# Reordering of weight splitting, seeding and normalisation steps in the scalar and vector streams of the two-layer routed adapter kernel

A Trainium2 kernel in raw Bass, reviewed for correctness before it was run.

## The reference

~~~python
import numpy as np
import jax
import jax.numpy as jnp
def _softmax(x, axis=-1):
    return jax.nn.softmax(x, axis=axis)
def _gelu(x):
    return jax.nn.gelu(x, approximate=True)
def _silu(x):
    return jax.nn.silu(x)
def _sigmoid(x):
    return jax.nn.sigmoid(x)
def _layernorm(x, axis=-1, eps=1e-05):
    m = jnp.mean(x, axis=axis, keepdims=True)
    v = jnp.var(x, axis=axis, keepdims=True)
    return (x - m) / jnp.sqrt(v + eps)
def _scatter_add(tgt, idx, src, axis=0):
    return tgt.at[idx].add(src)
def _segment_sum(src, seg, n):
    return jax.ops.segment_sum(src, seg, n)
kernel_name = 'mk_cond_seq_d2_seqx_r2_ed7e4c'
def setup_inputs(seed: int=0):
    np.random.seed(seed)
    _w = jnp.asarray
    def _rec_inputs():
        import jax
        import jax.numpy as jnp
        _rk = jax.random.key(seed)
        x = -1.528e-05 + 0.9999 * jax.random.normal(jax.random.fold_in(_rk, 1), (128, 128, 1024), jnp.float32)
        _lenS = 128 - jax.random.randint(jax.random.fold_in(_rk, 7), (128,), 0, max(1, 128 // 4) + 1, jnp.int32)
        _lenS2 = 128 - jax.random.randint(jax.random.fold_in(_rk, 8), (128,), 0, max(1, 128 // 4) + 1, jnp.int32)
        itok_B_1_2 = jax.random.randint(jax.random.fold_in(_rk, 11), (128,), 1, 3, jnp.int32)
        return (x, itok_B_1_2)
    x, itok_B_1_2 = _rec_inputs()
    def _L0_cond_setup():
        import jax, jax.numpy as jnp
        import numpy as np
        H = 1024
        K = 512
        R = 3
        B = 8
        S = 1024
        LN_EPS = 1e-05
        key = jax.random.key(seed)
        ks = jax.random.split(key, 8)
        sd_d = 1.0 / np.sqrt(H)
        sd_u = 1.0 / np.sqrt(K)
        return {'role': jax.random.randint(ks[0], (B,), 0, R), 'hidden_states': jax.random.normal(ks[1], (B, S, H), dtype=jnp.float32), 'W_down': jax.random.uniform(ks[2], (R, H, K), jnp.float32, -sd_d, sd_d), 'b_down': jax.random.uniform(ks[3], (R, K), jnp.float32, -sd_d, sd_d), 'W_up': jax.random.uniform(ks[4], (R, K, H), jnp.float32, -sd_u, sd_u), 'b_up': jax.random.uniform(ks[5], (R, H), jnp.float32, -sd_u, sd_u), 'gamma': jnp.ones((R, H), jnp.float32), 'beta': jnp.zeros((R, H), jnp.float32)}
    _L0_cond_all = _L0_cond_setup()
    _L0_cond_in = {k: v for k, v in _L0_cond_all.items() if k in ('W_down', 'b_down', 'W_up', 'b_up', 'gamma', 'beta')}
    del _L0_cond_all
    def _L1_cond_setup():
        import jax, jax.numpy as jnp
        import numpy as np
        B, S, H = (8, 1024, 1024)
        BN = 512
        E = 3
        LN_EPS = 1e-05
        key = jax.random.key(seed)
        ks = jax.random.split(key, 8)
        stream = jax.random.randint(ks[0], (B,), 0, E, dtype=jnp.int32)
        hidden_states = jax.random.normal(ks[1], (B, S, H), dtype=jnp.float32)
        W_down = jax.random.normal(ks[2], (E, H, BN), dtype=jnp.float32) * 0.02
        b_down = jnp.zeros((E, BN), dtype=jnp.float32)
        W_up = jax.random.normal(ks[3], (E, BN, H), dtype=jnp.float32) * 0.02
        b_up = jnp.zeros((E, H), dtype=jnp.float32)
        ln_w = jnp.ones((E, H), dtype=jnp.float32)
        ln_b = jnp.zeros((E, H), dtype=jnp.float32)
        return {'stream': stream, 'hidden_states': hidden_states, 'W_down': W_down, 'b_down': b_down, 'W_up': W_up, 'b_up': b_up, 'ln_w': ln_w, 'ln_b': ln_b}
    _L1_cond_all = _L1_cond_setup()
    _L1_cond_in = {k: v for k, v in _L1_cond_all.items() if k in ('W_down', 'b_down', 'W_up', 'b_up', 'ln_w', 'ln_b')}
    del _L1_cond_all
    return {'x': x, 'itok_B_1_2': itok_B_1_2, 'L0_cond_W_down': _L0_cond_in['W_down'], 'L0_cond_b_down': _L0_cond_in['b_down'], 'L0_cond_W_up': _L0_cond_in['W_up'], 'L0_cond_b_up': _L0_cond_in['b_up'], 'L0_cond_gamma': _L0_cond_in['gamma'], 'L0_cond_beta': _L0_cond_in['beta'], 'L1_cond_W_down': _L1_cond_in['W_down'], 'L1_cond_b_down': _L1_cond_in['b_down'], 'L1_cond_W_up': _L1_cond_in['W_up'], 'L1_cond_b_up': _L1_cond_in['b_up'], 'L1_cond_ln_w': _L1_cond_in['ln_w'], 'L1_cond_ln_b': _L1_cond_in['ln_b']}
def reference(x, itok_B_1_2, L0_cond_W_down, L0_cond_b_down, L0_cond_W_up, L0_cond_b_up, L0_cond_gamma, L0_cond_beta, L1_cond_W_down, L1_cond_b_down, L1_cond_W_up, L1_cond_b_up, L1_cond_ln_w, L1_cond_ln_b):
    import jax
    import jax.numpy as jnp
    def _L0_cond_ref(role, hidden_states, W_down, b_down, W_up, b_up, gamma, beta):
        import jax, jax.numpy as jnp
        import numpy as np
        H = 1024
        K = 512
        R = 3
        B = 8
        S = 1024
        LN_EPS = 1e-05
        h = jnp.einsum('bsh,bhk->bsk', hidden_states, W_down[role]) + b_down[role][:, None, :]
        h = jax.nn.gelu(h, approximate=False)
        u = jnp.einsum('bsk,bkh->bsh', h, W_up[role]) + b_up[role][:, None, :]
        y = hidden_states + u
        mean = jnp.mean(y, axis=-1, keepdims=True)
        var = jnp.mean(jnp.square(y - mean), axis=-1, keepdims=True)
        yn = (y - mean) * jax.lax.rsqrt(var + LN_EPS)
        return yn * gamma[role][:, None, :] + beta[role][:, None, :]
    def _L1_cond_ref(stream, hidden_states, W_down, b_down, W_up, b_up, ln_w, ln_b):
        import jax, jax.numpy as jnp
        import numpy as np
        B, S, H = (8, 1024, 1024)
        BN = 512
        E = 3
        LN_EPS = 1e-05
        Wd = W_down[stream]
        bd = b_down[stream]
        Wu = W_up[stream]
        bu = b_up[stream]
        g = ln_w[stream]
        b = ln_b[stream]
        residual = hidden_states
        h = jnp.einsum('bsh,bhk->bsk', hidden_states, Wd) + bd[:, None, :]
        h = jax.nn.gelu(h, approximate=False)
        h = jnp.einsum('bsk,bkh->bsh', h, Wu) + bu[:, None, :]
        h = residual + h
        mean = jnp.mean(h, axis=-1, keepdims=True)
        var = jnp.mean(jnp.square(h - mean), axis=-1, keepdims=True)
        h = (h - mean) * jax.lax.rsqrt(var + LN_EPS)
        return h * g[:, None, :] + b[:, None, :]
    x = _L0_cond_ref(itok_B_1_2, x, L0_cond_W_down, L0_cond_b_down, L0_cond_W_up, L0_cond_b_up, L0_cond_gamma, L0_cond_beta)
    x = _L1_cond_ref(itok_B_1_2, x, L1_cond_W_down, L1_cond_b_down, L1_cond_W_up, L1_cond_b_up, L1_cond_ln_w, L1_cond_ln_b)
    return x
_drawn_inputs = setup_inputs
def setup_inputs(seed=0):
    import zlib
    import numpy as np
    out = dict(_drawn_inputs(seed))
    spreads = {'L0_cond_gamma': (1.0, 0.2),
     'L0_cond_beta': (0.0, 0.1),
     'L1_cond_b_down': (0.0, 0.308),
     'L1_cond_b_up': (0.0, 0.1),
     'L1_cond_ln_w': (1.0, 0.2),
     'L1_cond_ln_b': (0.0, 0.1)}
    factors = {'L0_cond_b_down': 8.0}
    for name, (base, spread) in spreads.items():
        noise = np.random.default_rng([zlib.crc32(name.encode()), seed]).standard_normal(out[name].shape)
        drawn = base * np.exp(spread * noise) if base else spread * noise
        out[name] = jnp.asarray(drawn.astype(out[name].dtype))
    for name, factor in factors.items():
        out[name] = (out[name] * factor).astype(out[name].dtype)
    return out
~~~

## The kernel before

This version passed the check below.

~~~python
import concourse.bass as bass
import numpy as np
from concourse import mybir
from contextlib import ExitStack
NB = 128
H = 1024
K = 512
NP = NB // 2 + 1
NSLOT = 2 * NP
NPH = 2 * NP
XB = 6
M = 6
EPS = 1e-5
class Pair:
    def __init__(self, c, j=None):
        self.c, self.j = c, j
    def __add__(self, d):
        return Pair(self.c + d, self.j)
    def exists(self):
        return self.j is not None or 0 <= self.c < NPH
    def first(self):
        return self.j is None and self.c == 0
    def layer(self):
        return int(self.c >= NP)
    def times(self, per, plus=0):
        n = per * self.c + plus
        return n if self.j is None else self.j * (per * M) + n
    def slot(self, e):
        return 2 * (self.c % (XB // 2)) + e
    def lap(self, n):
        k = self.c // n + 1
        return k if self.j is None else self.j * (M // n) + k
def routed_adapters(nc, x, xB, itok, Wd, bd, Wu, bu, ga, be, out):
    fp32 = mybir.dt.float32
    fp32r = mybir.dt.float32r
    i32 = mybir.dt.int32
    ALU = mybir.AluOpType
    ACT = mybir.ActivationFunctionType
    ctx = ExitStack()
    with ctx:
        def sb(name, shape, dt=fp32):
            return ctx.enter_context(nc.sbuf_tensor(name, shape, dt))
        def pb(name, shape):
            return ctx.enter_context(nc.psum_tensor(name, shape, fp32))
        def sem(name):
            return ctx.enter_context(nc.semaphore(name))
        wdh = sb("wdh", [128, 8, K], fp32r)
        wdl = sb("wdl", [128, 8, K], fp32r)
        wuh = sb("wuh", [128, 7, 2, K], fp32r)
        wul = sb("wul", [128, 7, 2, K], fp32r)
        rwd = sb("rwd", [128, 8, K])
        rwu = sb("rwu", [128, 2, 2, 2, K])
        twu = sb("twu", [128, 2, 2, K])
        cbd = sb("cbd", [128, K])
        cbu = sb("cbu", [128, H])
        cgb = sb("cgb", [128, 2, H])
        xt = sb("xt", [128, XB, H])
        xq = sb("xq", [128, 2, 4, 256])
        xh = sb("xh", [128, 2, H], fp32r)
        xl = sb("xl", [128, 2, H], fp32r)
        hg = sb("hg", [128, 2, K])
        hq = sb("hq", [128, 2, 4, 128])
        hT = sb("hT", [128, 2, K])
        cs = sb("cs", [128, 4, 256])
        hh = sb("hh", [128, 7, 256], fp32r)
        hl = sb("hl", [128, 7, 256], fp32r)
        ys = sb("ys", [128, 2, 4])
        nmean = sb("nmean", [128, 4])
        ssq = sb("ssq", [128, 2, 2, 2])
        var = sb("var", [128, 4])
        rstd = sb("rstd", [128, 4])
        mhalf = sb("mhalf", [128, 1])
        rooth = sb("rooth", [128, 1])
        jf = sb("jf", [128, 1])
        ct = sb("ct", [128, 8])
        ci = sb("ci", [128, 2], i32)
        c_ord = sb("c_ord", [1, NSLOT], i32)
        c_q = sb("c_q", [1, NPH], i32)
        c_new = sb("c_new", [1, NPH], i32)
        rf, tf, kf = (xt[:, 0, (NB + 1) * n:(NB + 1) * (n + 1)] for n in range(3))
        less, z0, z1 = (xt[:, 1, NB * n:NB * (n + 1)] for n in range(3))
        m0, m1, oneh = (xt[:, 2, NSLOT * n:NSLOT * (n + 1)] for n in range(3))
        pD = [pb("pD0", [128, K]), pb("pD1", [128, K])]
        bX = [pb("bX0", [128, K]), pb("bX1", [128, K])]
        bZ = pb("bZ", [128, K])
        xT = pb("xT", [128, H])
        pC = pb("pC", [128, K])
        junk = pC
        zero = xt[:, 3, :]
        it = xt[:, 4, 0:NB + 1].bitcast(i32)
        io = xt[:, 5, 0:NSLOT + 1].bitcast(i32)
        htok = nc.dram_tensor("htok", [2, 128, K], fp32).ap()
        mid = nc.dram_tensor("mid", [NSLOT, 128, H], fp32).ap()
        s_it, s_io, s_id, s_p, s_oh, s_pc, s_ctl = (sem(n) for n in (
            "s_it", "s_io", "s_id", "s_p", "s_oh", "s_pc", "s_ctl"))
        s_rd = [sem(f"s_rd{k}") for k in range(2)]
        s_ru = sem("s_ru")
        f_rd = sem("f_rd")
        f_ru = sem("f_ru")
        s_bd = sem("s_bd")
        s_bu = sem("s_bu")
        s_gb = sem("s_gb")
        s_bz = sem("s_bz")
        s_cb = sem("s_cb")
        s_cg = sem("s_cg")
        s_seen = sem("s_seen")
        s_alone = sem("s_alone")
        s_zero = sem("s_zero")
        s_bits = sem("s_bits")
        s_wdh = sem("s_wdh")
        s_wdl = sem("s_wdl")
        s_wd = [sem(f"s_wd{k}") for k in range(2)]
        s_wuh = sem("s_wuh")
        s_wul = sem("s_wul")
        s_wu = [sem(f"s_wu{k}") for k in range(3)]
        s_sub = sem("s_sub")
        s_xq = [sem(f"s_xq{k}") for k in range(2)]
        s_x = [sem(f"s_x{k}") for k in range(XB)]
        s_st = [sem(f"s_st{k}") for k in range(XB)]
        s_T = sem("s_T")
        s_xh = sem("s_xh")
        s_xl = sem("s_xl")
        s_sd = sem("s_sd")
        s_Da = sem("s_Da")
        s_Db = sem("s_Db")
        s_hg = sem("s_hg")
        s_hs = [sem(f"s_hs{k}") for k in range(2)]
        s_hq = [sem(f"s_hq{k}") for k in range(2)]
        s_H = sem("s_H")
        s_S = sem("s_S")
        s_hh = sem("s_hh")
        s_hl = sem("s_hl")
        s_sx = sem("s_sx")
        s_sz = sem("s_sz")
        s_P = sem("s_P")
        s_v = sem("s_v")
        s_nm = sem("s_nm")
        s_sq = sem("s_sq")
        s_var = sem("s_var")
        s_rs = sem("s_rs")
        s_n = sem("s_n")
        s_z = sem("s_z")
        s_o = sem("s_o")
        def count(eng, s, p, per, plus):
            if p.exists():
                eng.wait_ge(s, p.times(per, plus))
        def steps(eng, body, low, high, ahead):
            for first in (6, NP + 5):
                for c in range(low, first):
                    body(Pair(c))
                turns = (first // NP * NP + NP - ahead - first) // M
                with eng.Fori(0, turns) as j:
                    for m in range(M):
                        body(Pair(first + m, j))
                low = first + M * turns
            for c in range(low, high):
                body(Pair(c))
        def halves(begin, end):
            def body(i):
                end(i + -1)
                begin(i)
            return body
        def plain_steps(eng, body, low, high):
            for c in range(low, M):
                body(Pair(c))
            turns = (NPH - M) // M
            with eng.Fori(0, turns) as j:
                for m in range(M):
                    body(Pair(M + m, j))
            for c in range(M + M * turns, high):
                body(Pair(c))
        def blocks_landed(eng, p, e):
            if p.layer() == 0:
                eng.wait_ge(s_xq[e], p.times(16, 16))
            else:
                eng.wait_ge(s_xq[e], p.times(64, 64 - 48 * NP))
        def turned(eng, p, e):
            eng.wait_ge(s_T, p.times(2, e + 1 - 2 * NP))
        def new_phase(eng, p):
            return eng.value_load(c_new[0:1, bass.ds(p.times(1), 1)], min_val=0, max_val=1)
        def when_new(eng, p, do):
            if p.first():
                do(p)
            elif p.exists():
                with eng.If(new_phase(eng, p) == 1):
                    do(p)
        class Phases:
            def __init__(self, eng, name):
                self.eng = eng
                self.reg = eng.alloc_register(name)
                eng.reg_mov(self.reg, 0)
            def next(self):
                before = self.eng.snap(self.reg)
                self.eng.reg_add(self.reg, self.reg, 1)
                return before
        b11, b12, b21, b22 = (rwu[:, g, :, n, :] for g in range(2) for n in range(2))
        t2, t4 = (twu[:, n, :, :] for n in range(2))
        block = ctx.enter_context(nc.Block())
        @block.sync
        def _(eng):
            eng.dma_start(it[:, 0:NB], itok.rearrange("(a n) -> a n", a=1).broadcast_to([128, NB])).then_inc(s_it, 16)
            eng.dma_start(it[:, NB:NB + 1], itok.rearrange("(n a) -> n a", a=1)).then_inc(s_it, 16)
            eng.wait_ge(s_ctl, 1)
            pd = Phases(eng, "sp_pd")
            pu = Phases(eng, "sp_pu")
            def adapter(p):
                return bass.ds(eng.value_load(c_q[0:1, bass.ds(p.times(1), 1)], min_val=0, max_val=5), 1)
            def item(p, e):
                s = p.times(2, e - 2 * NP * p.layer())
                return eng.value_load(c_ord[0:1, bass.ds(s, 1)], min_val=0, max_val=NB - 1)
            def down_weights(p):
                row, c = adapter(p), pd.next()
                eng.wait_ge(f_rd, c + 1)
                for h in range(2):
                    for a in range(4):
                        r = 256 * a + 128 * h
                        eng.dma_start(rwd[32 * a:32 * a + 32, 4 * h:4 * h + 4, :],
                                      Wd[row, r:r + 128, :].rearrange("a (k i) n -> (a i) k n", i=32))\
                           .then_inc(s_rd[h], 16)
                count(eng, s_sd, p + -1, 2, 2)
                eng.dma_start(cbd[:, :], bd[row, :].broadcast_to([128, K])).then_inc(s_bd, 16)
            def up_biases(p):
                row = adapter(p)
                count(eng, s_sx, p + -1, 1, 1)
                eng.dma_start(cbu[:, :], bu[row, :].broadcast_to([128, H])).then_inc(s_bu, 16)
            def gains(p):
                row = adapter(p)
                count(eng, s_o, p + -1, 2, 2)
                eng.dma_start(cgb[:, 0, :], ga[row, :].broadcast_to([128, H])).then_inc(s_gb, 16)
                eng.dma_start(cgb[:, 1, :], be[row, :].broadcast_to([128, H])).then_inc(s_gb, 16)
            def up_weights(p):
                row, c = adapter(p), pu.next()
                eng.wait_ge(f_ru, c + 1)
                for g in range(2):
                    for a in range(4):
                        r = 128 * a + 64 * g
                        eng.dma_start(rwu[32 * a:32 * a + 32, g, :, :, :].rearrange("p c n k -> p c (n k)"),
                                      Wu[row, r:r + 64, :].rearrange("a (k i) n -> (a i) k n", i=32)).then_inc(s_ru, 16)
            def load_blocks(p, e):
                if not p.exists():
                    return
                if p.layer() == 0:
                    o = item(p, e)
                    count(eng, s_xl, p + -1, 2, e + 1)
                    eng.dma_start(xq[:, e, :, :].rearrange("p b n -> p (b n)"),
                                  xB[bass.ds(o, 1), :, :].rearrange("a p n -> (a p) n")).then_inc(s_xq[e], 16)
                else:
                    o = p.times(2, e - 2 * NP)
                    if (p + -1).layer() == 0:
                        count(eng, s_xl, p + -1, 2, e + 1)
                    else:
                        turned(eng, p + -1, e)
                    for a in range(4):
                        eng.dma_start(xq[32 * a:32 * a + 32, e, :, :],
                                      mid[bass.ds(o, 1), :, 256 * a:256 * a + 256]
                                      .rearrange("a (b j) n -> (a j) b n", j=32)).then_inc(s_xq[e], 16)
            def load_rows(p, e):
                if p.exists():
                    k = p.slot(e)
                    o = item(p, e) if p.layer() == 0 else p.times(2, e - 2 * NP)
                    if (p + -3).exists():
                        eng.wait_ge(s_st[k], (p + -3).lap(3) * 16)
                    eng.dma_start(xt[:, k, :], (x if p.layer() == 0 else mid)[bass.ds(o, 1), :, :]
                                  .rearrange("a p n -> (a p) n")).then_inc(s_x[k], 16)
            def store(p, e):
                if p.exists():
                    k = p.slot(e)
                    o = p.times(2, e) if p.layer() == 0 else item(p, e)
                    if p.layer() == 1 and e == 1:
                        eng.wait_ge(s_st[p.slot(0)], p.lap(3) * 16)
                        eng.sem_inc(s_alone, 1)
                    if p.layer() == 1 and e == 0 and p.j is None and p.c == NPH - 1:
                        eng.wait_ge(s_st[(p + -1).slot(1)], (p + -1).lap(3) * 16)
                    count(eng, s_o, p, 2, e + 1)
                    eng.dma_start((mid if p.layer() == 0 else out)[bass.ds(o, 1), :, :].rearrange("a p n -> (a p) n"),
                                  xt[:, k, :]).then_inc(s_st[k], 16)
            def store_h(p, e):
                if p.exists():
                    if (p + -1).exists():
                        eng.wait_ge(s_hq[e], (p + -1).times(64, 64))
                        eng.sem_inc(s_alone, 1)
                    count(eng, s_hg, p, 2, e + 1)
                    eng.dma_start(htok[e, :, :], hg[:, e, :]).then_inc(s_hs[e], 16)
            def load_h(p, e):
                if p.exists():
                    count(eng, s_H, p + -1, 2, e + 1)
                    eng.sem_inc(s_alone, 1)
                    eng.wait_ge(s_hs[e], p.times(16, 16))
                    for a in range(4):
                        eng.dma_start(hq[32 * a:32 * a + 32, e, :, :],
                                      htok[e, :, 128 * a:128 * a + 128].rearrange("(b j) n -> j b n", j=32))\
                           .then_inc(s_hq[e], 16)
            load_blocks(Pair(0), 0)
            down_weights(Pair(0))
            def step(i):
                u, v, w, z = i + -3, i + -1, i + -2, i + -4
                load_h(v, 0)
                store_h(v, 1)
                load_blocks(i + 1, 1)
                load_h(v, 1)
                if not (i + 1).first():
                    when_new(eng, i + 1, down_weights)
                load_rows(w, 0)
                load_rows(w, 1)
                if not v.first():
                    when_new(eng, v, up_weights)
                store(z, 0)
                store_h(i, 0)
                load_blocks(i + 2, 0)
                store(z, 1)
                when_new(eng, u, gains)
                if (i + 1).first():
                    up_weights(i + 1)
                    up_biases(i + 1)
                if not v.first():
                    when_new(eng, v, up_biases)
            steps(eng, step, -1, NPH + 4, 2)
            for k in range(XB):
                p = Pair(NPH - 3 + k // 2)
                eng.wait_ge(s_st[p.slot(k % 2)], p.lap(3) * 16)
        @block.gpsimd
        def _(eng):
            eng.iota(io[:, 0:NSLOT], pattern=[[1, NSLOT]], base=0, channel_multiplier=0).then_inc(s_io, 1)
            eng.iota(io[:, NSLOT:NSLOT + 1], pattern=[[1, 1]], base=0, channel_multiplier=1).then_inc(s_io, 1)
            eng.memset(mhalf[:, :], -0.5).then_inc(s_id, 1)
            eng.memset(rooth[:, :], float(H) ** 0.5).then_inc(s_id, 1)
            eng.memset(zero[:, :], 0.0).then_inc(s_zero, 1)
            eng.wait_ge(s_id, 2)
            eng.wait_ge(s_ctl, 1)
            pg = Phases(eng, "pl_gb")
            def take_gb(p):
                eng.wait_ge(s_gb, pg.next() * 32 + 32)
                eng.sem_inc(s_seen, 1)
            def norm(p):
                if p.exists():
                    n = 2 * (p.c % 2)
                    count(eng, s_var, p, 1, 1)
                    eng.tensor_tensor(rstd[:, n:n + 2], var[:, n:n + 2], mhalf[:, 0:1].broadcast_to([128, 2]), ALU.pow)\
                       .then_inc(s_rs, 1)
                    count(eng, s_rs, p, 2, 1)
                    eng.tensor_tensor(rstd[:, n:n + 2], rstd[:, n:n + 2], rooth[:, 0:1].broadcast_to([128, 2]), ALU.mult)\
                       .then_inc(s_rs, 1)
            def shift(p, e):
                if p.exists():
                    k = p.slot(e)
                    count(eng, s_z, p, 2, e + 1)
                    eng.tensor_tensor(xt[:, k, :], xt[:, k, :], cgb[:, 1, :], ALU.add).then_inc(s_o, 1)
            def sums(p):
                if p.exists():
                    a1, a2 = hT[:, 0, 0:256], hT[:, 0, 256:512]
                    b1, b2 = hT[:, 1, 0:256], hT[:, 1, 256:512]
                    count(eng, s_hl, p + -1, 4, 3)
                    count(eng, s_H, p, 2, 2)
                    eng.tensor_tensor(cs[:, 0, :], b1, b2, ALU.add).then_inc(s_S, 1)
                    count(eng, s_S, p, 4, 1)
                    eng.tensor_tensor(cs[:, 1, :], cs[:, 0, :], a1, ALU.subtract).then_inc(s_S, 1)
                    eng.tensor_tensor(cs[:, 2, :], a1, b1, ALU.subtract).then_inc(s_S, 1)
                    count(eng, s_S, p, 4, 2)
                    eng.tensor_tensor(cs[:, 3, :], a2, cs[:, 1, :], ALU.subtract).then_inc(s_S, 1)
            def step(i):
                w, z = i + -2, i + -4
                sums(w)
                if z.exists():
                    when_new(eng, z, take_gb)
                    eng.sem_inc(s_cg, 1)
                norm(z)
                shift(z, 0)
                shift(z, 1)
            plain_steps(eng, step, 0, NPH + 4)
        @block.tensor
        def _(eng):
            eng.wait_ge(s_oh, 2)
            eng.matmul(pC[0:1, 0:NSLOT], jf[:, :], oneh[:, :], start=True, stop=True)
            eng.matmul(pC[0:1, NSLOT:2 * NSLOT], rf[:, NB:NB + 1], oneh[:, :], start=False, stop=True,
                       skip_group_check=True).then_inc(s_pc, 1)
            eng.wait_ge(s_zero, 1)
            for bank in pD + bX:
                eng.matmul(bank[:, :], zero[:, 0:128], zero[:, 0:K], start=True, stop=True)
            eng.matmul(bZ[:, :], zero[:, 0:128], zero[:, 0:K], start=True, stop=True).then_inc(s_bits, 1)
            def down(i, e, q):
                if i.exists():
                    if q == 0:
                        count(eng, s_xl, i, 2, e + 1)
                        count(eng, s_sd, i, 2, e + 1)
                    if e == 0 and q % 2 == 0:
                        count(eng, s_wd[q // 2], i, 1, 1)
                    for k in (2 * q, 2 * q + 1):
                        for n, (a, w) in enumerate(((xh, wdh), (xh, wdl), (xl, wdh))):
                            last = eng.matmul(pD[e][:, :], a[:, e, 128 * k:128 * k + 128], w[:, k, :],
                                              start=False, stop=(k == 7 and n == 2), skip_group_check=True)
                    if e == 1:
                        last.then_inc(s_Db, 1)
                    elif q == 3:
                        last.then_inc(s_Da, 1)
            def product(u, n, left, bank, start=False):
                if u.exists():
                    count(eng, s_wu[min(n // 2, 2)], u, 1, 1)
                    for c in range(2):
                        for m, (a, w) in enumerate(((hh, wuh), (hh, wul), (hl, wuh))):
                            last = eng.matmul(bank[:, :], a[:, left, 128 * c:128 * c + 128], w[:, n, c, :],
                                              start=(start and c == 0 and m == 0), stop=(c == 1 and m == 2),
                                              skip_group_check=True)
                    last.then_inc(s_P, 1)
            def step(i):
                u = i + -3
                X = bX[u.c % 2]
                count(eng, s_hl, u, 4, 1)
                count(eng, s_sx, u, 1, 1)
                product(u, 0, 0, X)
                down(i, 0, 0)
                count(eng, s_hl, u, 4, 2)
                count(eng, s_sz, u, 1, 1)
                product(u, 1, 1, bZ)
                down(i, 0, 1)
                count(eng, s_v, u, 7, 1)
                product(u, 2, 2, X)
                down(i, 0, 2)
                count(eng, s_hl, u, 4, 3)
                count(eng, s_v, u, 7, 2)
                product(u, 3, 4, bZ)
                down(i, 0, 3)
                count(eng, s_v, u, 7, 3)
                product(u, 4, 3, X)
                down(i, 1, 0)
                count(eng, s_hl, u, 4, 4)
                count(eng, s_v, u, 7, 4)
                product(u, 5, 5, bZ, True)
                down(i, 1, 1)
                count(eng, s_v, u, 7, 5)
                product(u, 6, 6, X)
                down(i, 1, 2)
                down(i, 1, 3)
            plain_steps(eng, step, 0, NPH + 3)
        @block.scalar
        def _(eng):
            eng.wait_ge(s_ctl, 1)
            pd = [Phases(eng, f"ac_pd{g}") for g in range(2)]
            pg = [Phases(eng, f"ac_pu{g}") for g in range(3)]
            def high_wd(p, c, q):
                count(eng, s_Db, p + -1, 4, q + 1)
                eng.wait_ge(s_rd[q // 2], c * 64 + 64)
                eng.activation(wdh[:, 2 * q:2 * q + 2, :], rwd[:, 2 * q:2 * q + 2, :], ACT.Copy).then_inc(s_wdh, 1)
            def take_wd_0(p):
                c = pd[0].next()
                high_wd(p, c, 0)
                high_wd(p, c, 1)
                eng.wait_ge(s_bd, c * 16 + 16)
                eng.sem_inc(s_seen, 1)
            def take_wd_1(p):
                c = pd[1].next()
                high_wd(p, c, 2)
                high_wd(p, c, 3)
            def high_wu(n, block):
                eng.activation(wuh[:, n, :, :], block, ACT.Copy).then_inc(s_wuh, 1)
            def take_wu_0(p):
                c = pg[0].next()
                count(eng, s_P, p + -1, 7, 2)
                eng.wait_ge(s_ru, c * 128 + 128)
                high_wu(0, b11)
                eng.wait_ge(s_sub, c * 4 + 1)
                high_wu(1, b12)
            def take_wu_1(p):
                c = pg[1].next()
                count(eng, s_P, p + -1, 7, 4)
                eng.wait_ge(s_sub, c * 4 + 2)
                high_wu(2, t2)
                high_wu(3, b22)
            def take_wu_2(p):
                c = pg[2].next()
                eng.wait_ge(s_sub, c * 4 + 4)
                count(eng, s_P, p + -1, 7, 7)
                high_wu(4, b11)
                high_wu(5, b21)
                high_wu(6, t4)
            def high_x(p, e):
                if p.exists():
                    if p.layer() == 0:
                        blocks_landed(eng, p, e)
                        src = xq[:, e, :, :].rearrange("p b n -> p (b n)")
                    else:
                        turned(eng, p, e)
                        src = xT[:, :]
                    if e == 0:
                        count(eng, s_Da, p + -1, 1, 1)
                    else:
                        count(eng, s_Db, p + -1, 4, 4)
                    eng.activation(xh[:, e, :], src, ACT.Copy).then_inc(s_xh, 1)
            def gelu(p, e):
                if p.exists():
                    if e == 0:
                        count(eng, s_Da, p, 1, 1)
                    else:
                        count(eng, s_Db, p, 4, 4)
                    if (p + -1).exists():
                        eng.wait_ge(s_hs[e], (p + -1).times(16, 16))
                    eng.activation(hg[:, e, :], pD[e][:, :], ACT.Gelu).then_inc(s_hg, 1)
            def seed_d(p, e):
                if p.exists():
                    count(eng, s_hg, p + -1, 2, e + 1)
                    eng.activation(pD[e][:, :], cbd[:, :], ACT.Copy).then_inc(s_sd, 1)
            def seed_x(p):
                if p.exists():
                    count(eng, s_v, p + -2, 7, 7)
                    eng.activation(bX[p.c % 2][:, :], cbu[:, 0:K], ACT.Copy).then_inc(s_sx, 1)
            def seed_z(p):
                if p.exists():
                    count(eng, s_cb, p, 1, 1)
                    count(eng, s_v, p + -1, 7, 6)
                    eng.activation(bZ[:, :], cbu[:, K:H], ACT.Copy).then_inc(s_sz, 1)
            def high_h(w, g):
                u = w + -1
                if w.exists():
                    count(eng, s_P, u, 7, 2 * g + 1)
                    if g == 0:
                        count(eng, s_H, w, 2, 1)
                        dst, src = hh[:, 0, :], hT[:, 0, 0:256]
                    elif g == 3:
                        count(eng, s_H, w, 2, 2)
                        dst, src = hh[:, 5:7, :], hT[:, :, 256:512]
                    else:
                        count(eng, s_S, w, 4, 2 * g)
                        dst, src = hh[:, 2 * g - 1:2 * g + 1, :], cs[:, 2 * g - 2:2 * g, :]
                    eng.activation(dst, src, ACT.Copy).then_inc(s_hh, 1)
            def square(u, e, m):
                if u.exists():
                    b = u.c % 2
                    n = 2 * b + e
                    k = 2 * e + m
                    if m == 0:
                        count(eng, s_nm, u, 2, e + 1)
                    count(eng, s_sq, u, 4, k)
                    eng.activation(junk[:, :], xt[:, u.slot(e), K * m:K * m + K], ACT.Square, bias=nmean[:, n:n + 1],
                                   accum_out=ssq[:, b, m, e:e + 1]).then_inc(s_sq, 1)
            def normal(p, e):
                if p.exists():
                    n, k = 2 * (p.c % 2) + e, p.slot(e)
                    count(eng, s_rs, p, 2, 2)
                    count(eng, s_n, p, 2, e + 1)
                    eng.activation(xt[:, k, :], xt[:, k, :], ACT.Copy, scale=rstd[:, n:n + 1]).then_inc(s_z, 1)
            eng.wait_ge(s_bits, 1)
            def begin(i):
                high_x(i, 1)
                gelu(i + -1, 1)
                seed_d(i, 1)
                high_h(i + -2, 0)
                when_new(eng, i + -3, take_wu_2)
                when_new(eng, i, take_wd_1)
            def end(i):
                u, w = i + -3, i + -2
                high_h(w, 1)
                when_new(eng, w, take_wu_0)
                normal(u + -1, 0)
                high_x(i + 1, 0)
                gelu(i, 0)
                high_h(w, 2)
                normal(u + -1, 1)
                seed_z(w)
                seed_x(w)
                when_new(eng, i + 1, take_wd_0)
                seed_d(i + 1, 0)
                when_new(eng, w, take_wu_1)
                square(u, 0, 0)
                square(u, 0, 1)
                high_h(w, 3)
                square(u, 1, 0)
                square(u, 1, 1)
            steps(eng, halves(begin, end), -1, NPH + 5, 0)
        @block.vector
        def _(eng):
            chain = [0]
            def link(ins):
                chain[0] += 1
                ins.then_inc(s_p, 1)
                eng.wait_ge(s_p, chain[0])
            n0, n1, par0, par1, own, pos, edge = (ct[:, n:n + 1] for n in range(7))
            eng.wait_ge(s_it, 32)
            eng.wait_ge(s_io, 2)
            eng.tensor_copy(jf[:, :], io[:, NSLOT:NSLOT + 1]).then_inc(s_oh, 1)
            link(eng.tensor_scalar(tf[:, :], it[:, :], 0.0, 3.0, ALU.is_lt, ALU.mult))
            link(eng.tensor_tensor(tf[:, :], tf[:, :], it[:, :], ALU.add))
            link(eng.tensor_scalar(rf[:, :], tf[:, :], 0.0, 2.0, ALU.max, ALU.min))
            eng.tensor_scalar(z0[:, :], rf[:, 0:NB], 0.0, None, ALU.is_equal).then_inc(s_p, 1)
            eng.tensor_scalar(z1[:, :], rf[:, 0:NB], 1.0, None, ALU.is_equal).then_inc(s_p, 1)
            eng.scalar_tensor_tensor(out=kf[:, 0:NB], in0=rf[:, 0:NB], scalar=float(NB), in1=io[:, 0:NB],
                                     op0=ALU.mult, op1=ALU.add).then_inc(s_p, 1)
            chain[0] += 3
            link(eng.scalar_tensor_tensor(out=own, in0=rf[:, NB:NB + 1], scalar=float(NB),
                                          in1=io[:, NSLOT:NSLOT + 1], op0=ALU.mult, op1=ALU.add))
            eng.reduce_sum(n0, z0[:, :], mybir.AxisListType.X).then_inc(s_p, 1)
            eng.reduce_sum(n1, z1[:, :], mybir.AxisListType.X).then_inc(s_p, 1)
            chain[0] += 2
            link(eng.tensor_scalar(less[:, :], kf[:, 0:NB], own, None, ALU.is_lt))
            eng.tensor_copy(ci[:, :], ct[:, 0:2]).then_inc(s_p, 1)
            chain[0] += 1
            link(eng.reduce_sum(pos, less[:, :], mybir.AxisListType.X))
            link(eng.tensor_scalar(ci[:, :], ci[:, :], 1, None, ALU.bitwise_and))
            link(eng.tensor_copy(ct[:, 2:4], ci[:, :]))
            eng.tensor_scalar(m0[:, :], io[:, 0:NSLOT], n0, par0, ALU.is_ge, ALU.mult).then_inc(s_p, 1)
            chain[0] += 1
            link(eng.tensor_scalar(edge, n1, n0, par0, ALU.add, ALU.add))
            eng.tensor_tensor(m0[:, :], io[:, 0:NSLOT], m0[:, :], ALU.subtract).then_inc(s_p, 1)
            chain[0] += 1
            link(eng.tensor_scalar(m1[:, :], io[:, 0:NSLOT], edge, par1, ALU.is_ge, ALU.mult))
            link(eng.tensor_tensor(m0[:, :], m0[:, :], m1[:, :], ALU.subtract))
            eng.tensor_scalar(oneh[:, :], m0[:, :], float(NB - 1), pos, ALU.min, ALU.is_equal).then_inc(s_oh, 1)
            eng.wait_ge(s_pc, 1)
            heads = pC[0:1, NSLOT:2 * NSLOT].rearrange("p (n two) -> p n two", two=2)[:, :, 0]
            eng.tensor_copy(c_ord[:, :], pC[0:1, 0:NSLOT])
            eng.tensor_copy(c_q[:, 0:NP], heads)
            eng.memset(c_new[:, 0:1], 1)
            link(eng.tensor_scalar(c_q[:, NP:NPH], heads, 3.0, None, ALU.add))
            eng.tensor_tensor(c_new[:, 1:NPH], c_q[:, 1:NPH], c_q[:, 0:NPH - 1], ALU.not_equal).then_inc(s_ctl, 1)
            eng.sem_inc(f_rd, 1)
            eng.sem_inc(f_ru, 1)
            eng.wait_ge(s_ctl, 1)
            pd = [Phases(eng, f"ve_pd{g}") for g in range(2)]
            pt = Phases(eng, "ve_pt")
            pg = [Phases(eng, f"ve_pu{g}") for g in range(3)]
            def low_wd(c, q):
                eng.wait_ge(s_wdh, c * 4 + (q + 1))
                s = slice(2 * q, 2 * q + 2)
                eng.tensor_tensor(wdl[:, s, :], rwd[:, s, :], wdh[:, s, :].bitcast(fp32), ALU.subtract)\
                   .then_inc(s_wdl, 1)
            def take_wd_0(p):
                c = pd[0].next()
                low_wd(c, 0)
                low_wd(c, 1)
                eng.wait_ge(s_wdl, c * 4 + 2)
                eng.sem_inc(s_seen, 1)
            def take_wd_1(p):
                c = pd[1].next()
                low_wd(c, 2)
                low_wd(c, 3)
                eng.wait_ge(s_wdl, c * 4 + 4)
                eng.sem_inc(f_rd, 1)
            def low_wu(c, n, block):
                eng.wait_ge(s_wuh, c + (n + 1))
                eng.tensor_tensor(wul[:, n, :, :], block, wuh[:, n, :, :].bitcast(fp32), ALU.subtract)\
                   .then_inc(s_wul, 1)
            def factors(p):
                c = pt.next()
                eng.wait_ge(s_ru, c * 128 + 128)
                eng.tensor_tensor(b12, b12, b11, ALU.subtract).then_inc(s_sub, 1)
                eng.wait_ge(s_sub, c * 4 + 1)
                eng.tensor_tensor(t2, b22, b12, ALU.subtract).then_inc(s_sub, 1)
                eng.wait_ge(s_sub, c * 4 + 2)
                eng.sem_inc(s_seen, 1)
            def take_wu_0(p):
                c = pg[0].next()
                low_wu(c * 7, 0, b11)
                low_wu(c * 7, 1, b12)
                eng.wait_ge(s_bu, c * 16 + 16)
                eng.tensor_tensor(cbu[:, K:H], cbu[:, K:H], cbu[:, 0:K], ALU.subtract).then_inc(s_bz, 1)
                eng.wait_ge(s_wul, c * 7 + 2)
                eng.sem_inc(s_seen, 1)
                eng.wait_ge(s_bz, c + 1)
                eng.sem_inc(s_seen, 1)
            def take_wu_1(p):
                c = pg[1].next()
                low_wu(c * 7, 2, t2)
                low_wu(c * 7, 3, b22)
                eng.tensor_tensor(t4, b21, t2, ALU.subtract).then_inc(s_sub, 1)
                eng.wait_ge(s_wul, c * 7 + 1)
                eng.tensor_tensor(b11, t2, b11, ALU.subtract).then_inc(s_sub, 1)
                eng.wait_ge(s_wul, c * 7 + 4)
                eng.sem_inc(s_seen, 1)
            def take_wu_2(p):
                c = pg[2].next()
                low_wu(c * 7, 4, b11)
                low_wu(c * 7, 5, b21)
                low_wu(c * 7, 6, t4)
                eng.wait_ge(s_wul, c * 7 + 7)
                eng.sem_inc(f_ru, 1)
            def ready(p, s):
                if p.exists():
                    eng.sem_inc(s, 1)
            def transpose_x(p, e):
                if p.exists() and p.layer() == 1:
                    blocks_landed(eng, p, e)
                    if e == 0:
                        count(eng, s_xl, p + -1, 2, 2)
                    else:
                        count(eng, s_xl, p, 2, 1)
                    eng.transpose(xT[:, :].rearrange("p (k b j) -> p k b j", b=4, j=32),
                                  xq[:, e, :, :].rearrange("p b (k i) -> p k b i", i=32)).then_inc(s_T, 1)
            def low_x(p, e):
                if p.exists():
                    src = xT[:, :] if p.layer() == 1 else xq[:, e, :, :].rearrange("p b n -> p (b n)")
                    count(eng, s_xh, p, 2, e + 1)
                    eng.tensor_tensor(xl[:, e, :], src, xh[:, e, :].bitcast(fp32), ALU.subtract).then_inc(s_xl, 1)
            def transpose_h(p, e):
                if p.exists():
                    eng.wait_ge(s_hq[e], p.times(64, 64))
                    count(eng, s_S, p + -1, 4, 4)
                    count(eng, s_hl, p + -1, 4, 4)
                    eng.transpose(hT[:, e, :].rearrange("p (k b j) -> p k b j", b=4, j=32),
                                  hq[:, e, :, :].rearrange("p b (k i) -> p k b i", i=32)).then_inc(s_H, 1)
            def low_h(w, g):
                if w.exists():
                    if g == 0:
                        blocks, src = hl[:, 0, :], hT[:, 0, 0:256]
                        high = hh[:, 0, :]
                    elif g == 3:
                        blocks, src, high = hl[:, 5:7, :], hT[:, :, 256:512], hh[:, 5:7, :]
                    else:
                        n = 2 * g - 1
                        blocks, high = hl[:, n:n + 2, :], hh[:, n:n + 2, :]
                        src = cs[:, n - 1:n + 1, :]
                    count(eng, s_hh, w, 4, g + 1)
                    eng.tensor_tensor(blocks, src, high.bitcast(fp32), ALU.subtract).then_inc(s_hl, 1)
            def half(u, e, n):
                return xt[:, u.slot(e), K * n:K * n + K]
            def onto(u, n, bank, e, m):
                if u.exists():
                    if n < 3:
                        eng.wait_ge(s_x[u.slot(e)], u.lap(3) * 16)
                    count(eng, s_P, u, 7, n)
                    eng.tensor_tensor(half(u, e, m), bank[:, :], half(u, e, m), ALU.add).then_inc(s_v, 1)
            def last_onto(u, n, bank, e, m, after):
                if u.exists():
                    b = u.c % 2
                    if after is not None:
                        count(eng, s_v, u, 7, after)
                    count(eng, s_P, u, 7, n)
                    eng.scalar_tensor_tensor(out=half(u, e, m), in0=bank[:, :], scalar=1.0, in1=half(u, e, m),
                                             op0=ALU.mult, op1=ALU.add,
                                             accum_out=ys[:, b, 2 * e + m:2 * e + m + 1]).then_inc(s_v, 1)
            def mean(u, e, n):
                if u.exists():
                    b = u.c % 2
                    count(eng, s_v, u, 7, n)
                    eng.tensor_scalar(nmean[:, 2 * b + e:2 * b + e + 1], ys[:, b, 2 * e:2 * e + 1],
                                      ys[:, b, 2 * e + 1:2 * e + 2], -1.0 / H, ALU.add, ALU.mult).then_inc(s_nm, 1)
            def variance(u):
                if u.exists():
                    b = u.c % 2
                    count(eng, s_sq, u, 4, 4)
                    eng.scalar_tensor_tensor(out=var[:, 2 * b:2 * b + 2], in0=ssq[:, b, 0, :], scalar=H * EPS,
                                             in1=ssq[:, b, 1, :], op0=ALU.add, op1=ALU.add).then_inc(s_var, 1)
            def scale(u, e):
                if u.exists():
                    n, k = 2 * (u.c % 2) + e, u.slot(e)
                    count(eng, s_sq, u, 4, 2 * e + 2)
                    count(eng, s_cg, u, 1, 1)
                    eng.scalar_tensor_tensor(out=xt[:, k, :], in0=xt[:, k, :], scalar=nmean[:, n:n + 1],
                                             in1=cgb[:, 0, :], op0=ALU.add, op1=ALU.mult).then_inc(s_n, 1)
            def begin(i):
                u, w = i + -3, i + -2
                transpose_h(w, 0)
                transpose_h(w, 1)
                onto(u, 1, bX[u.c % 2], 0, 0)
                low_x(i, 1)
                onto(u, 2, bZ, 1, 1)
                when_new(eng, u, take_wu_2)
                ready(u, s_wu[2])
                when_new(eng, i, take_wd_1)
                ready(i, s_wd[1])
                low_h(w, 0)
                when_new(eng, w, factors)
            def end(i):
                u, w = i + -3, i + -2
                X = bX[u.c % 2]
                onto(u, 3, X, 0, 1)
                variance(u + -1)
                scale(u + -1, 0)
                transpose_x(i + 1, 0)
                low_h(w, 1)
                when_new(eng, w, take_wu_0)
                ready(w, s_wu[0])
                ready(w, s_cb)
                last_onto(u, 4, bZ, 0, 1, 3)
                scale(u + -1, 1)
                last_onto(u, 5, X, 1, 1, 2)
                low_x(i + 1, 0)
                last_onto(u, 6, bZ, 0, 0, 1)
                mean(u, 0, 6)
                when_new(eng, i + 1, take_wd_0)
                ready(i + 1, s_wd[0])
                transpose_x(i + 1, 1)
                low_h(w, 2)
                when_new(eng, w, take_wu_1)
                ready(w, s_wu[1])
                last_onto(u, 7, X, 1, 0, None)
                mean(u, 1, 7)
                low_h(w, 3)
            steps(eng, halves(begin, end), -1, NPH + 5, 0)
_OUT = ((NB, 128, H), "float32")
def kernel(x, itok_B_1_2, L0_cond_W_down, L0_cond_b_down, L0_cond_W_up, L0_cond_b_up, L0_cond_gamma, L0_cond_beta,
           L1_cond_W_down, L1_cond_b_down, L1_cond_W_up, L1_cond_b_up, L1_cond_ln_w, L1_cond_ln_b):
    import concourse.bacc as bacc
    from concourse.bass_utils import run_bass_kernel_spmd
    given = {
        "x": x,
        "xB": np.asarray(x).reshape(NB, 128, 4, 8, 32).transpose(0, 2, 4, 3, 1).reshape(NB, 128, H),
        "itok": itok_B_1_2,
        "Wd": np.concatenate([L0_cond_W_down, L1_cond_W_down]),
        "bd": np.concatenate([L0_cond_b_down, L1_cond_b_down]),
        "Wu": np.concatenate([L0_cond_W_up, L1_cond_W_up]),
        "bu": np.concatenate([L0_cond_b_up, L1_cond_b_up]),
        "ga": np.concatenate([L0_cond_gamma, L1_cond_ln_w]),
        "be": np.concatenate([L0_cond_beta, L1_cond_ln_b]),
    }
    nc = bacc.Bacc("TRN2", target_bir_lowering=False, num_devices=1, dynamic_dma_scratch_size=512)
    arrays, args = {}, []
    for name, a in given.items():
        a = np.ascontiguousarray(a)
        arrays[f"in_{name}"] = a
        args.append(nc.dram_tensor(f"in_{name}", a.shape, mybir.dt.from_np(a.dtype), kind="ExternalInput").ap())
    out = nc.dram_tensor("out_0", _OUT[0], mybir.dt.from_np(np.dtype(_OUT[1])), kind="ExternalOutput").ap()
    routed_adapters(nc, *args, out)
    r = run_bass_kernel_spmd(nc, [arrays], core_ids=[0])
    return r.results[0]["out_0"]
~~~

## The change

The change feeds the tensor engine's down projection earlier at a change of adapter. The second half of the down weights is split at the head of `begin` on the scalar engine, and before `low_x(i, 1)` on the vector engine. In `end`, the first half and `seed_d` move ahead of the second normalisation and the PSUM seeds. `seed_x` now runs before `seed_z`, since its bank frees earlier, and `low_h(w, 0)` no longer stands behind `take_wu_2`. The arithmetic is meant to stay the same.

~~~diff
--- before.py
+++ after.py
@@ -538,27 +538,27 @@
                     count(eng, s_n, p, 2, e + 1)
                     eng.activation(xt[:, k, :], xt[:, k, :], ACT.Copy, scale=rstd[:, n:n + 1]).then_inc(s_z, 1)
             eng.wait_ge(s_bits, 1)
             def begin(i):
+                when_new(eng, i, take_wd_1)
                 high_x(i, 1)
                 gelu(i + -1, 1)
                 seed_d(i, 1)
                 high_h(i + -2, 0)
                 when_new(eng, i + -3, take_wu_2)
-                when_new(eng, i, take_wd_1)
             def end(i):
                 u, w = i + -3, i + -2
                 high_h(w, 1)
                 when_new(eng, w, take_wu_0)
                 normal(u + -1, 0)
                 high_x(i + 1, 0)
                 gelu(i, 0)
                 high_h(w, 2)
-                normal(u + -1, 1)
-                seed_z(w)
-                seed_x(w)
                 when_new(eng, i + 1, take_wd_0)
                 seed_d(i + 1, 0)
+                normal(u + -1, 1)
+                seed_x(w)
+                seed_z(w)
                 when_new(eng, w, take_wu_1)
                 square(u, 0, 0)
                 square(u, 0, 1)
                 high_h(w, 3)
@@ -748,15 +748,15 @@
                 u, w = i + -3, i + -2
                 transpose_h(w, 0)
                 transpose_h(w, 1)
                 onto(u, 1, bX[u.c % 2], 0, 0)
+                when_new(eng, i, take_wd_1)
+                ready(i, s_wd[1])
                 low_x(i, 1)
                 onto(u, 2, bZ, 1, 1)
+                low_h(w, 0)
                 when_new(eng, u, take_wu_2)
                 ready(u, s_wu[2])
-                when_new(eng, i, take_wd_1)
-                ready(i, s_wd[1])
-                low_h(w, 0)
                 when_new(eng, w, factors)
             def end(i):
                 u, w = i + -3, i + -2
                 X = bX[u.c % 2]
~~~

## The check

The check is the build for the chip, then a run in the instruction-level simulator with its race detector on. The run must end, and the outputs must be finite and agree with the reference within bounds. The ways it can end:

A. it passes
B. a data race: two accesses to the same memory (SBUF, PSUM or DRAM) that nothing orders, a PSUM bank conflict among them
C. a semaphore race: a wait that different increments can meet, or an increment or clear that is not ordered with a wait and can change what the wait sees
D. deadlock or hang: instructions wait on each other for ever, whether the build finds the cycle, the simulator stops, or the run times out
E. NaN or inf turns up in an output or on the way
F. wrong values: finite, but they differ from the reference by more than the check allows
G. a read of memory that was never written or still holds another tile's data, or an access out of bounds
H. the build refuses the kernel: no space, an operand or instruction that the hardware rules do not allow, or a check of the builder such as low-precision accumulation
I. the chip stops the program with an error

## The review, before the run

Only program order on the scalar and vector engines changes. The risk is any wait that also covered a neighbouring instruction through its position in the stream.

**`cbu`, landing before the read.** The sync queue writes it in `up_biases` and signals `s_bu`. Only the vector engine waits on `s_bu`, in `take_wu_0`; `ready(w, s_cb)` follows.
- `seed_z` waits with `count(eng, s_cb, p, 1, 1)`. `seed_x` reads `cbu[:, 0:K]` and waits only with `count(eng, s_v, p + -2, 7, 7)`. Before the change, `seed_z` ran first and its `s_cb` wait covered `seed_x`. Now `seed_x` runs first.
- For w >= 2 another path remains. `normal(u + -1, 1)` waits for `s_n` from `scale(u + -1, 1)`, which the vector engine issues after `ready(w, s_cb)`.
- For w = 0 and 1, `u + -1` is pair -2 or -1, so `normal` does nothing, and the `s_v` count is skipped too.
- If pair 3 starts no phase, scalar `end(2)` before `seed_x(0)` waits on `s_S`, `s_ru`, `s_sub` >= 1, `s_xq`, `s_Da`, `s_hs` and `s_hg`. None of these follows the vector's `s_bu` wait. `s_ru` covers the `Wu` transfers, not the bias. `s_hs` covers later transfers from the same issuing engine, and the Trainium skill's DMA page says completion is not FIFO per issuing engine.
- The DMA write and the read by `seed_x(0)` are therefore unordered, though the bytes have probably landed by then.

**`cbu`, reuse.** `up_biases(p)` waits with `count(eng, s_sx, p + -1, 1, 1)` and then overwrites all 1024 columns.
- With `seed_z` first, `s_sx` meant both readers of the old bias had finished. Now it means only `seed_x` has.
- At p = 65 the layer changes; `c_q` gains 3, so the phase is certainly new. Sync passes at `s_sx` >= 65, which `seed_x(64)` meets.
- `seed_z(64)` comes afterwards and still needs `s_v` >= 7*63 + 6 = 447 before it reads `cbu[:, K:H]`.
- Sync's other waits in that step include `s_o` for pair 62 and `s_T` from `transpose_x(67, 0)`. The vector engine issues that `transpose_x` before `last_onto(u, 6, ...)`. None comes after `seed_z(64)`.
- The bias DMA can thus overwrite the upper half before or during the read. The same happens at the role change inside each layer.

**Deadlock.**
- Scalar `take_wd_1(i)` needs `s_Db` up to 4(i-1)+4. Tensor `step(i-1)` supplies it from work in `begin(i-1)` and `end(i-1)`. `high_x(i, 1)` already waited for that value.
- Vector `take_wd_1(i)` needs `s_wdh`, now at the head of scalar `begin(i)`. The preceding `onto(u, 1, ...)` needs `product(u, 0)`, whose inputs come from `begin(i-1)` and `end(i-1)`.
- The earlier `take_wd_0(i+1)` needs `s_Db` at 4i+2, so `product(u, 5)`, so `last_onto(u, 4)`. Nothing before that in vector `end(i)` waits for a later scalar instruction. No cycle was found.

**Down weights.** `high_wd` still waits on `s_Db` and `s_rd`, `low_wd` still follows `s_wdh`, and `f_rd` is still raised after `s_wdl`. Safe.

**`cbd`.** `take_wd_0` still precedes `seed_d(i + 1, 0)`. Safe.

**`hl[:, 0]`.** `low_h(w, 0)` follows `s_hh`, and `high_h(w, 0)` waits for `product(u, 0)`. Its move past `take_wu_2` is safe.

**PSUM banks.** `seed_x` keeps `s_v` 7 of pair p-2 for its alternating bank. `seed_z` keeps `s_v` 6 of pair p-1 for `bZ`. Safe.

**Semaphore counts.** Every increment is kept, with one producer order per semaphore that anything waits on. Shapes, dtypes and arithmetic are unchanged, so the build should accept the kernel.

The least trusted place is the pair `seed_x(w)` then `seed_z(w)`. The swap removes the landing guard from the first pairs and breaks the release that `up_biases` relies on. A wrong upper-half bias could follow, but the race detector should report the unordered access first.

Chances: A 4%, B 89%, C 1%, D 2%, E 0.5%, F 2%, G 1%, H 0.3%, I 0.2%.

Forecast: B.

## The result

The version failed with a data race.

~~~text
RaceCondition: Single-core race (core 0)
WRITE(cbu) without proper synchronization with prior op READ(cbu) which is Activation instruction #555, but this WRITE is only synchronized with Activation instructions through #554. The current op is SDMA packets on HWDGE queue of SP (qSPDynamicHW) engines 0,1,2,3,4,5,6,7,8,9,10,11,12,13,14,15 (#533 on engine 0).
Prior Instruction I-14278 : ACT Activation wait:S[s_v]>=R[Activation_tmp_14275] out=[dt.float32@bZ_set:[[512, 128], [1, 512]]] in=[dt.float32@cbu_set+512:[[1024, 128], [1, 512]], 0, 1, 0] func=ActivationFunctionType.Copy  update:S[s_sz]++1
Current Instruction I-2266 :  SP DMACopy out=[dt.float32@cbu_set:[[1024, 128], [1, 1024]], R64[SP_bcreg0_lo:SP_bcreg0_hi]] in=[dt.float32@in_bu_set:R[SP_tmp_2264][[0, 128], [1, 1024]], R64[SP_bcreg0_lo:SP_bcreg0_hi]] queue=qSPDynamicHW mode=Copy oob_is_err=True cce_op=AluOpType.bypass single_packet=False ant_dge_precooked=True  update:S[s_bu]+=16
~~~

## The repair

A later version passed the same check. Against the failing version:

~~~diff
--- before.py
+++ after.py
@@ -221,7 +221,7 @@
                 eng.dma_start(cbd[:, :], bd[row, :].broadcast_to([128, K])).then_inc(s_bd, 16)
             def up_biases(p):
                 row = adapter(p)
-                count(eng, s_sx, p + -1, 1, 1)
+                count(eng, s_sz, p + -1, 1, 1)
                 eng.dma_start(cbu[:, :], bu[row, :].broadcast_to([128, H])).then_inc(s_bu, 16)
             def gains(p):
                 row = adapter(p)
~~~

## Why

**The fault.** `cbu` holds the up-projection bias. The sync queue refills all 1024 columns in `up_biases`. On the scalar engine `seed_x` reads `cbu[:, 0:K]` and raises `s_sx`, and `seed_z` reads `cbu[:, K:H]` and raises `s_sz`. The refill is released by one line:

`count(eng, s_sx, p + -1, 1, 1)`

That line names only one of the two readers. It was enough while `seed_z(w)` stood before `seed_x(w)`: a completed `seed_x` meant that the `seed_z` before it on the same in-order engine was done as well. The change swapped the two, so `s_sx` of a pair no longer says anything about `seed_z` of the same pair.

**Order of events, for a pair p that starts a new phase.**
1. Scalar `end(p+1)` runs `seed_x(p-1)`, and `s_sx` reaches p.
2. Sync, in its step p+1, passes the wait `s_sx` >= p and issues the bias transfer.
3. Scalar then reaches `seed_z(p-1)`. It still needs `s_v` >= 7(p-2)+6, which is raised by `last_onto(u, 6, bZ, 0, 0, 1)` for u = p-2.

Unless pair p-1 starts a phase as well, sync's other waits in that step do not reach past step 3. (If it does, `up_weights(p)` waits for the `f_ru` of `take_wu_2(p-1)`, which scalar reaches after `seed_z(p-1)`.) In layer 0, for example, `load_blocks(i + 2, 0)` needs `low_x(p+2, 0)`, which the vector engine issues just before that `last_onto`.

**The message fits exactly.** The prior read is `in=[dt.float32@cbu_set+512` with `update:S[s_sz]++1`, which is `seed_z`. The write is the DMA with `update:S[s_bu]+=16`, which is `up_biases`. The read is Activation #555 and the write is synchronized "through #554": short by one instruction, the `seed_x` directly before it.

**Which instance.** The read's wait is `S[s_v]>=R[Activation_tmp_14275]`, a register value, so it lies in a `Fori` body.
- Scalar's `steps` loops cover i = 6 to 59 and i = 70 to 129, and a body i seeds pair i-3.
- The reported read therefore belongs to a pair in 3–56 or 67–126. `seed_z(64)`, at the layer boundary, is unrolled and is not the one reported.
- That points to a role change inside a layer. The message does not name the layer. The scalar stream runs 18 activations per pair and 11 more per phase, so if #555 counts them in execution order, the read is `seed_z(29)` in layer 0 and pair 30 starts the new phase.

**The repair.** Its only line makes `up_biases` wait on `s_sz` of pair p-1. `seed_z` is now the later reader on an in-order engine, so its completion covers `seed_x` too. The `s_cb` wait inside `seed_z` also places the vector engine's in-place subtraction on `cbu` before the refill. This cures the fault: both reads are finished before the DMA is issued. Every reordering of the change stays in the passing version, the moves of `take_wd_0`, `take_wd_1`, `low_h(w, 0)` and `normal` included, so none of those is at fault.

**Not settled.** The result prints one race, so it does not show whether the layer boundary would have been reported too. `seed_x` has also lost the cover of `seed_z`'s `s_cb` wait, and the repair does not give it back. For pairs from 2 on, `s_n` covers the landing of the bias. For pair 0, the wait on `s_hs` in `gelu(1, 0)` appears to cover it. For pair 1 no path was found if pair 1 starts a new phase, which needs only one or two tokens in the first role. No run shown is known to exercise that case. The cost in time of the later release is not shown either.

## On a chip

Harm is possible on a chip: after `s_sx` nothing holds the DMA back, so it can overwrite `cbu[:, K:H]` before or while `seed_z` reads it, and `bZ` would be seeded with part or all of the next adapter's raw bias. This rests on the code and on the Trainium skill's architecture overview, which says that engines run independently unless a semaphore orders them. No chip run is shown, so how often the timing would do it is unknown.

## The review in hindsight

The forecast was right, and the deciding step was the reuse check on `cbu`: "Now it means only `seed_x` has." The review then named some of sync's other waits and found none after `seed_z`, which is the tool's message in advance. Its worked example, p = 65, is not the instance reported. The register wait puts that one inside a loop, which the review's sentence on role changes inside a layer covers.

One finding does not stand as written: "The DMA write and the read by `seed_x(0)` are therefore unordered". The review dismissed `s_hs` because completion is not FIFO per issuing engine. The Trainium skill's DMA page also says that a semaphore increment lands only after every earlier write from that SDMA engine. The tool lists engines 0–15 for the bias transfer, and `store_h` moves 128 partitions on both sides, so by that page's rule it uses 16 as well. `store_h(0, 0)` is issued in sync step 0, after `up_biases(0)` in step -1, and `gelu(1, 0)` waits for its full 16. Pair 0 is thus ordered, and the passing version keeps that code unchanged. Counting the engines of both transfers would have shown it. The doubt about pair 1 remains open.

## What to carry to other kernels

When two readers of one buffer on an in-order engine are swapped, find every wait that releases the buffer and check that it names the reader that is now last. A semaphore of the later reader may have covered the earlier one only by its place in the program. Check the landing side as well: the reader that moves to the front loses whatever wait the other one made before it.
